# A change to a kernel

A Trainium2 kernel in raw Bass. Each change is traced through the code before it is run; then its result is given, and at the end why.

## The inputs

From the reference program:

~~~python
kernel_name = 'mk_gnn_preln_d2_gnn_r8_5fbe4b'
~~~

The reference program's inputs, by name, type and shape:

~~~text
x: float32 [1250, 512]
src: int32 [40000]
dst: int32 [40000]
edge_attr_512: float32 [40000, 512]
L0_gnn_Wm: float32 [512, 512]
L0_gnn_bm: float32 [512]
L0_gnn_Wu: float32 [512, 1024]
L0_gnn_bu: float32 [512]
L0_gnn_gamma: float32 [512]
L0_gnn_beta: float32 [512]
L1_gnn_W1: float32 [512, 1024]
L1_gnn_b1: float32 [1024]
L1_gnn_W2: float32 [1024, 512]
L1_gnn_b2: float32 [512]
L1_gnn_eps: float32 [1]
~~~

## The kernel

This version passes the check below. Parts that the changes do not touch are left out, as marked.

~~~python
from contextlib import ExitStack
import concourse.bass as bass
from concourse import mybir
F32 = mybir.dt.float32
F32R = mybir.dt.float32r
BF16 = mybir.dt.bfloat16
I32 = mybir.dt.int32
U16 = mybir.dt.uint16
ALU = mybir.AluOpType
ACT = mybir.ActivationFunctionType
AX = mybir.AxisListType
P = 128
# ... lines 13 to 16 left out
TURNS = 2
W = 22
# ... lines 19 to 25 stand in the diff
def gnn_kernel(nc, x, src, dst, edge, Wm, bm, Wu, bu, gamma, beta, W1, b1, W2, b2, eps, out):
    N, D = x.shape
    E = edge.shape[0]
    HID = W1.shape[1]
    NT = -(-N // P)
    NP = NT * P
    TAIL = N - (NT - 1) * P
    FC = D // P
    KC = HID // P
    GE = SUB * P
    NG = -(-E // GE)
    ETAIL = E - (NG - 1) * GE
    GP = NG + 1
    HB = NT
    KW = HB * W
    AW = NP + W
# ... lines 42 to 71 stand in the diff
    CONV_AT = FULL + 1
    PIECE_AT = FULL + 2
# ... lines 74 to 79 left out
    assert IN_LOOP <= 2 * NT and HAS_AT[-1] < NG and DEG_AT < OUT_AT and len(FOLD_AT) == HB - 1
    assert len(BIAS_AT) == NT and all(BIAS_AT[b] <= HAS_AT[b] for b in range(NT))
# ... lines 82 to 84 left out
    def place(name, shape, dt, offset=None):
        size = mybir.dt.size(dt)
        for n in shape[1:]:
            size *= n
        if offset is None:
            offset = at[0]
            at[0] += -(-size // 32) * 32
        return nc.alloc_sbuf_tensor_at(name, shape, dt, offset=offset), offset
# ... lines 93 to 106 stand in the diff
    bmB, _ = place("bmB", [P, FC, QUAD], F32, hh_at + 18432)
    onesP, _ = place("onesP", [P, P], F32, hh_at + 18944)
    acc, _ = place("acc", [P, NP], U16, w1_at)
    Dsum, _ = place("Dsum", [P, NP], F32, w1_at + NP * 2)
    TB = 3
    xt = [place(f"xt{i}", [P, D], F32, w1_at + i * 2048)[0] for i in range(TB)]
    PAIRS = -(-NG // 2)
    stream_at = at[0]
    ea = [place(f"ea{s}", [P, SUB, D], F32)[0] for s in range(SLOTS)]
    oneD = [place(f"oneD{s}", [P, SUB, W], F32)[0] for s in range(SUM_HOTS)]
    packed_sums = [place(f"packed_sums{s}", [P, D // 2], F32)[0] for s in range(TURNS)]
    turned_sums = [place(f"turned_sums{s}", [P, D // 2], F32)[0] for s in range(TURNS)]
    oneK = [place("oneK0", [P, 2, 2, KW, 2], BF16)[0]]
    at[0] = -(-at[0] // 64) * 64
    ARc, arc_at = place("ARc", [P, NT, 512], F32R)
    ARd, _ = place("ARd", [P, NT, 256], F32R, arc_at + NT * 256 * 4)
    AR, _ = place("AR", [P, NT, NP], F32R, stream_at)
    hid, _ = place("hid", [P, KC, NP], F32, stream_at)
# ... lines 125 to 128 left out
    dst_i, _ = place("dst_i", [P, GE], I32, arc_at + 8 * GE * 4)
    src_i, _ = place("src_i", [P, GE], I32, arc_at + 9 * GE * 4)
# ... lines 131 to 135 left out
    genE, _ = place("genE", [P, SUB, D], F32, arc_at)
# ... lines 137 to 140 left out
    rest, _ = place("rest", [P, D], F32, idx_at)
# ... lines 142 to 144 left out
    parts, _ = place("parts", [P, 2, D], F32, gen_at)
    genD, _ = place("genD", [P, SUB, P], F32, gen_at)
    genS, _ = place("genS", [P, SUB, P], BF16, gen_at + SUB * P * 4)
    genK, _ = place("genK", [P, SUB, P], BF16, gen_at + SUB * P * 6)
    idxT["hit"], _ = place("T_hit", [P, SUB, GP], F32, gen_at + SUB * P * 8)
    assert SUB * P * 8 + SUB * GP * 4 <= TB * 2048
    iotaF, _ = place("iotaF", [P, P], F32)
    iotaP, _ = place("iotaP", [P, 256, 2], BF16)
    ident, _ = place("ident", [P, P], F32)
    gammaB, _ = place("gammaB", [P, D], F32)
    buB, bu_at = place("buB", [P, D], F32)
    betaB, _ = place("betaB", [P, D], F32, bu_at)
    cbB, cb_at = place("cbB", [P, D], F32)
    b2B, _ = place("b2B", [P, D], F32, cb_at)
    pid, _ = place("pid", [P, 1], F32)
    onesF, _ = place("onesF", [P, 1], F32)
    mhalf, _ = place("mhalf", [P, NT], F32)
    bmC, _ = place("bmC", [P, FC], F32)
    b1C, _ = place("b1C", [P, KC], F32)
    epsC, epsC_at = place("epsC", [P, 1], F32)
    eps1, _ = place("eps1", [P, 1], F32)
    warm, _ = place("warm", [P, 1], F32, epsC_at)
    m4, _ = place("m4", [P, 4], F32)
    offs, _ = place("offs", [P, 4], U16)
    offrow, _ = place("offrow", [1, NG * 4], U16)
    most, _ = place("most", [P, 1], F32)
    most1_f, _ = place("most1_f", [1, 1], F32)
    most1, _ = place("most1", [1, 1], I32)
    nunc_f, _ = place("nunc_f", [1, 2], F32)
    nunc, _ = place("nunc", [1, 2], I32)
    stats, _ = place("stats", [P, NT, 6], F32)
    mv, _ = place("mv", [P, NT, 2], F32)
    mv2, _ = place("mv2", [P, NT, 2], F32)
    ve, _ = place("ve", [P, NT], F32)
    ve2, _ = place("ve2", [P, NT], F32)
    rs, _ = place("rs", [P, NT], F32)
    rs2, _ = place("rs2", [P, NT], F32)
    rs0, _ = place("rs0", [P, NT], F32)
    nb0, _ = place("nb0", [P, NT], F32)
    nb, _ = place("nb", [P, NT], F32)
    degs, _ = place("degs", [P, NT], F32)
    rdeg, _ = place("rdeg", [P, NT], F32)
    has, _ = place("has", [P, NT], F32)
    assert at[0] <= nc.sbuf_usable_end, at[0] - nc.sbuf_usable_end
    ctx = ExitStack()
    with ctx:
        ps = ctx.enter_context(nc.psum_tensor("ps", [P, 8, 512], F32))
        def sem(name):
            return ctx.enter_context(nc.semaphore(name))
        add_step = sem("add_step")
# ... lines 195 to 202 stand in the diff
        c_mm = sem("c_mm")
        cb_done = sem("cb_done")
        centered = sem("centered")
        consts = sem("consts")
# ... lines 207 to 210 left out
        ct_done = sem("ct_done")
# ... lines 212 to 249 left out
        ln0 = sem("ln0")
# ... lines 251 to 257 left out
        offs_in = sem("offs_in")
# ... lines 259 to 262 left out
        prep = sem("prep")
# ... lines 264 to 274 left out
        sums_zero = sem("sums_zero")
# ... lines 276 to 288 left out
        wu1_in = sem("wu1_in")
        wu2_in = [sem(f"wu2_in{half}") for half in range(2)]
        wuT_done = sem("wuT_done")
# ... lines 292 to 295 left out
        x_in = sem("x_in")
# ... lines 297 to 303 left out
        edge_tail = edge[(NG - 1) * GE:E, :].rearrange("(p j) d -> p j d", j=2)
        TP = ETAIL // 2
        GEN = NG * (1 + HB)
        @block.sync
        def _(sp):
            sp.wait_ge(pads_set, 2)
# ... lines 310 to 316 stand in the diff
                    sp.wait_ge(sums_done, n - SLOTS + 1)
                if n < NG - 1:
                    sp.dma_start(ea[n % SLOTS][:].rearrange("p (h j) d -> p h j d", h=2), edge_g[n]).then_inc(ea_in[n % SLOTS], 16)
                else:
                    sp.dma_start(ea[n % SLOTS][0:TP, 0:2, :], edge_tail).then_inc(ea_in[n % SLOTS], 16)
                if n == 1:
# ... lines 323 to 328 stand in the diff
                if n == SMALL_AT:
                    sp.dma_start(b1C[:], b1.rearrange("(k p) -> p k", p=P), allow_slow_non_contiguous=True).then_inc(small_in, 16)
                if n == SMALL_AT + 4:
                    sp.dma_start(epsC[:], eps.rearrange("(a d) -> a d", a=1).broadcast_to([P, 1])).then_inc(small_in, 16)
                if n == SMALL_AT + 8:
                    sp.dma_start(gammaB[:], gamma.rearrange("(a d) -> a d", a=1).broadcast_to([P, D])).then_inc(late_in, 16)
                if n == GEN_AT + 2:
                    sp.wait_ge(prep, PREP_ALL)
                    uncovered = sp.value_load(nunc[0:1, 0:1], min_val=0, max_val=2 * E)
# ... lines 338 to 348 left out
            sp.dma_start(betaB[:], beta.rearrange("(a d) -> a d", a=1).broadcast_to([P, D])).then_inc(late_in, 16)
            sp.wait_ge(deg_step, 3 + NT)
            sp.dma_start(b2B[:], b2.rearrange("(a d) -> a d", a=1).broadcast_to([P, D])).then_inc(late_in, 16)
# ... lines 352 to 365 left out
            for b in range(NT):
                rows = P if b < NT - 1 else TAIL
                sp.wait_ge(y_done, b + 1)
                sp.dma_start(out[b * P:b * P + rows, :], U[0:rows, b, :]).then_inc(stored, 16)
            sp.wait_ge(stored, 16 * NT)
        @block.gpsimd
        def _(pool):
            nc.gpsimd.memset(dst_i[:], NP - 1).then_inc(pads_set, 1)
            nc.gpsimd.memset(src_i[:], 0).then_inc(pads_set, 1)
            nc.gpsimd.iota(iotaF[:], [[1, P]], base=0, channel_multiplier=0, allow_small_or_imprecise_dtypes=True).then_inc(consts, 1)
            nc.gpsimd.iota(pid[:], [[1, 1]], base=0, channel_multiplier=1, allow_small_or_imprecise_dtypes=True).then_inc(consts, 1)
            nc.gpsimd.memset(mhalf[:], -0.5).then_inc(consts, 1)
            nc.gpsimd.memset(onesF[:], 1.0).then_inc(consts, 1)
            nc.gpsimd.memset(offs[:], 0).then_inc(consts, 1)
            nc.gpsimd.memset(X[:, NT - 1, :], 0.0).then_inc(pads_set, 1)
            nc.gpsimd.iota(iotaP[:], [[1, 256], [0, 2]], base=0, channel_multiplier=0, allow_small_or_imprecise_dtypes=True).then_inc(consts, 1)
# ... lines 382 to 386 left out
            pool.wait_ge(consts, 3)
            pool.wait_ge(ve_ready, 1)
            nc.gpsimd.tensor_tensor(rs0[:], ve[:], mhalf[:], ALU.pow).then_inc(rs_ready, 1)
            def add_sums_of(n):
# ... lines 391 to 393 left out
                for half, first in enumerate((loaded[0] & 0xFFFF, loaded[0] >> 16)):
                    first = nc.s_assert_within(first, 0, NP - 1, skip_runtime_bounds_check_because="each is the least of indices of nodes")
                    cols = aggT[:, :, bass.ds(first, W)]
                    if half == 0:
                        pool.wait_ge(turned_out, n + 1)
                    if n > 0 or half > 0:
                        pool.wait_ge(early_step, n * 2 + half)
                    sums = turned_sums[n % TURNS][:].rearrange("p (f q) -> p f q", f=FC)[:, :, half * QUAD:half * QUAD + W]
                    nc.gpsimd.tensor_tensor(cols, sums, cols, ALU.add).then_inc(early_step, 1)
            pool.wait_ge(offs_in, 16)
            pool.wait_ge(sums_zero, 1)
# ... lines 405 to 416 left out
            with pool.Fori(0, NT) as b:
                t = U[:, bass.ds(b, 1), :]
                nc.gpsimd.tensor_tensor(t, t, b2B[:].rearrange("p (a d) -> p a d", a=1), ALU.add).then_inc(res_step, 1)
                pool.wait_ge(res_step, b * 3 + 1)
                nc.gpsimd.tensor_tensor(t, t, Hh[:, bass.ds(b, 1), :].bitcast(F32), ALU.add).then_inc(res_step, 1)
                pool.wait_ge(res_step, b * 3 + 2)
                nc.gpsimd.tensor_tensor(t, t, Hl[:, bass.ds(b, 1), :].bitcast(F32), ALU.add).then_inc(res_step, 1)
        @block.scalar
# ... lines 425 to 435 stand in the diff
            def zero_counts(first, last):
                words = A16[:, first:last, :].bitcast(F32)
                nc.scalar.activation(words, iotaF[:, 0:1].rearrange("p (a b) -> p a b", a=1).broadcast_to(list(words.shape)), ACT.Copy,
# ... lines 439 to 449 stand in the diff
                    act.wait_ge(turned, n - TURNS + 1)
                nc.scalar.copy(packed_sums[n % TURNS][:], ps[:, n % 2, 0:D // 2]).then_inc(packed_out, 1)
            def turned_copy(n):
# ... lines 453 to 455 left out
                nc.scalar.copy(turned_sums[n % TURNS][:], ps[:, 2 + n % 2, 0:D // 2]).then_inc(turned_out, 1)
            def h0(b):
                if b == 0:
                    act.wait_ge(nb_ready, 1)
                nc.scalar.activation(X[:, b, :], X[:, b, :], ACT.Relu, bias=nb0[:, b:b + 1], scale=rs0[:, b:b + 1]).then_inc(h0_ready, 1)
            def transposed_h0(b):
                act.wait_ge(hT_mm, b + 1)
                nc.scalar.copy(U[:, b, :], ps[:, ASIDE_BANK["transpose", b], :]).then_inc(hT_done, 1)
            def u1_out(b):
                act.wait_ge(u1_mm, b + 1)
                nc.scalar.copy(U[:, b, :], ps[:, ASIDE_BANK["u1", b], :]).then_inc(u1_done, 1)
# ... lines 467 to 472 stand in the diff
                act.wait_ge(h0_ready, b + 1)
                nc.scalar.copy(Hh[:, b, :], X[:, b, :]).then_inc(hi0_ready, 1)
            def piece_conv(i):
# ... lines 476 to 481 left out
                    act.wait_ge(piece_mm, 2 * NT)
# ... lines 483 to 489 stand in the diff
                for b in range(NT):
                    if U_AT[b][FC - 1] == n - 1:
                        u1_out(b)
                if n < EARLY:
# ... lines 494 to 507 stand in the diff
                        h0(b)
# ... lines 509 to 513 left out
            nc.scalar.activation(eps1[:], epsC[:], ACT.Copy, bias=1.0).then_inc(eps_ready, 1)
# ... lines 515 to 519 left out
            large = act.value_load(most1[0:1, 0:1], min_val=0, max_val=E + P)
# ... lines 521 to 527 left out
            def full_conv(c):
                nc.scalar.copy(AR[:, c, :], A16[:, c, 0:NP]).then_inc(conv, 1)
            def h0_again(b):
# ... lines 531 to 533 left out
                nc.scalar.activation(h0t[b % TB][:], xt[b % TB][:], ACT.Relu, bias=nb0[:, b:b + 1], scale=rs0[:, b:b + 1]).then_inc(h0t_ready, 1)
# ... lines 535 to 537 left out
            def h1(b):
                act.wait_ge(nb2_ready, b + 1)
                act.wait_ge(piece_mm, 2 * NT + b + 1)
                nc.scalar.activation(X[:, b, :], U[:, b, :], ACT.Relu, bias=nb[:, b:b + 1], scale=rs2[:, b:b + 1]).then_inc(h1_ready, 1)
            def h1_high(b):
                act.wait_ge(h1_ready, b + 1)
                nc.scalar.copy(Hh[:, b, :], X[:, b, :]).then_inc(hi1_ready, 1)
            def h1T(b):
                act.wait_ge(h1T_mm, b + 1)
                act.wait_ge(c_mm, b + 1)
                nc.scalar.activation(aggT[:, :, b * P:(b + 1) * P], ps[:, 6 + b % 2, :].rearrange("p (f n) -> p f n", f=FC),
                                     ACT.Copy, scale=eps1[:, 0:1]).then_inc(h1T_done, 1)
# ... lines 550 to 562 left out
            def hidden(start, cols, n):
                for k in range(KC):
                    act.wait_ge(hid_mm, n * KC + k + 1)
                    nc.scalar.activation(hid[:, k, bass.ds(start, cols)], ps[:, CHUNK_BANK[k % 4], 0:cols], ACT.Relu,
                                         bias=b1C[:, k:k + 1]).then_inc(hid_done, 1)
            with act.Fori(0, NQ - 1) as q:
                hidden(q * 512, 512, q)
            hidden(QS[-1][0], N - QS[-1][0], NQ - 1)
        @block.vector
        def _(dve):
            V = nc.vector
            count = [0]
            def step(ins):
                count[0] += 1
                ins.then_inc(prep, 1)
                dve.wait_ge(prep, count[0])
            V.memset(ps[:, 0:2, 0:256], 0.0).then_inc(banks_zero, 1)
            dve.wait_ge(consts, 2)
            V.tensor_scalar(ident[:], iotaF[:], pid[:, 0:1], None, ALU.is_equal).then_inc(ident_ready, 1)
            dve.wait_ge(idx_in, 64)
            G = slice(0, NG)
            def halves(t):
# ... lines 585 to 601 stand in the diff
            step(V.tensor_reduce(m4[G, 2:3], big[G, :], AX.X, ALU.add))
            step(V.tensor_copy(offs[G, 2:3], m4[G, 2:3]))
            assert count[0] == PREP_OFFS
# ... lines 605 to 612 left out
            def sums_hots(n):
                if n >= SUM_HOTS:
                    dve.wait_ge(sums_done, n - SUM_HOTS + 1)
                n1 = idxT["srel"][:, :, n:n + 1].broadcast_to([P, SUB, W])
                V.tensor_tensor(oneD[n % SUM_HOTS][:], iotaF[:, 0:W].rearrange("p (a n) -> p a n", a=1).broadcast_to([P, SUB, W]), n1,
# ... lines 618 to 636 left out
            def add_counts(m, half, first):
                cols = A16[:, :, bass.ds(first, W)]
                if half == 0:
                    dve.wait_ge(counts_done, m + 1)
                if m > 0 or half > 0:
                    dve.wait_ge(add_step, m * 2 + half)
                V.tensor_tensor(cols, ps[:, 4 + m % 2, half * KW:(half + 1) * KW].rearrange("p (h w) -> p h w", w=W), cols, ALU.add).then_inc(add_step, 1)
            def turn_blocks(n):
# ... lines 645 to 649 left out
                V.transpose(turned_sums[n % TURNS][:], ps[:, n % 2, 0:D // 2]).then_inc(blocks_turned, 1)
            def add_sums_of(n, half, first):
                cols = aggT[:, :, bass.ds(first, W)]
# ... lines 653 to 659 left out
                V.tensor_tensor(cols, sums, cols, ALU.add).then_inc(sum_step, 1)
            def bias_out():
                dve.wait_ge(ct_mm, FC + 1)
                V.tensor_copy(cbB[:], ps[:, ASIDE_BANK["product", FC], :]).then_inc(cb_done, 1)
            def add_bias(b):
# ... lines 665 to 667 left out
                V.tensor_tensor(U[:, b, :], U[:, b, :], buB[:], ALU.add).then_inc(bu_added, 1)
            def low_h0(b):
                dve.wait_ge(hi0_ready, b + 1)
                dve.wait_ge(hT_mm, b + 1)
                V.tensor_tensor(Hl[:, b, :], X[:, b, :], Hh[:, b, :].bitcast(F32), ALU.subtract).then_inc(low0_ready, 1)
            def fold(c):
                if c > 1:
                    dve.wait_ge(fold_step, c - 1)
                here = A16[:, c, 0:NP]
# ... lines 677 to 680 left out
                V.tensor_tensor(Dsum[:] if c == HB - 1 else acc[:], before, here, ALU.add).then_inc(fold_step, 1)
            def degrees():
                dve.wait_ge(deg_mm, 1)
                V.tensor_reduce(most1_f[0:1, 0:1], ps[0:1, DEG_BANK, 256:256 + P], AX.X, ALU.max).then_inc(most_ready, 1)
# ... lines 685 to 690 left out
            def has_bias(b):
# ... lines 692 to 695 left out
                V.scalar_tensor_tensor(U[:, b, :], cbB[:], has[:, b:b + 1], U[:, b, :], ALU.mult, ALU.add).then_inc(deg_step, 1)
            def piece_out(q, f):
                start, cols = QS[q]
                part = aggT[:, f, start:start + cols]
                V.tensor_tensor(part, ps[:, 4 + f, 0:cols], part, ALU.add).then_inc(agg_done, 1)
# ... lines 701 to 703 left out
            dve.wait_ge(consts, 6)
# ... lines 705 to 709 left out
                key_hots(p)
                source_hots(p)
# ... lines 712 to 727 stand in the diff
                if n > EARLY:
                    turn_blocks(n - 1)
# ... lines 730 to 732 left out
                for m in COUNTS[n]:
# ... lines 734 to 738 left out
                    elif ahead < PAIRS:
# ... lines 740 to 743 left out
                if n == OUT_AT:
# ... lines 745 to 748 left out
                    dve.wait_ge(agg_done, FC)
                if n > EARLY:
                    for half in range(2):
                        add_sums_of(n - 1, half, sum_first[half])
                if n < len(MOMENTS):
# ... lines 754 to 762 stand in the diff
                    bias_out()
                for b in range(NT):
                    if HH_AT[b] == n:
                        low_h0(b)
                for c in range(1, HB):
                    if FOLD_AT[c - 1] == n:
                        fold(c)
                if n == FOLD_AT[-1] + 1:
                    dve.wait_ge(fold_step, HB - 1)
                    V.tensor_reduce(most[:], Dsum[:], AX.X, ALU.max).then_inc(fold_step, 1)
# ... lines 773 to 780 left out
                if n == GEN_AT:
                    dve.wait_ge(add_step, COUNTED[n] * 2)
                    uncovered = dve.value_load(nunc[0:1, 0:1], min_val=0, max_val=2 * E)
                    with dve.If(uncovered > 0):
                        dve.wait_ge(early_step, n * 2)
                        V.tensor_scalar(valid[G, :], dst_f[G, :], 1.0, None, ALU.add).then_inc(gen_prep, 1)
                        V.memset(idxT["hit"][:], 0.0).then_inc(gen_out, 1)
                        dve.wait_ge(gen_prep, 1)
                        V.tensor_tensor(big[G, :], valid[G, :], big[G, :], ALU.mult).then_inc(gen_prep, 1)
                        dve.wait_ge(gen_prep, 2)
                        V.tensor_scalar(big[G, :], big[G, :], 1.0, None, ALU.subtract).then_inc(gen_prep, 1)
# ... lines 792 to 798 left out
                        with dve.Fori(0, NT) as b:
                            with dve.Fori(0, NG) as g:
# ... lines 801 to 805 left out
                                V.tensor_tensor(aggT[:, :, bass.ds(b * P, P)], ps[:, 7, :].rearrange("p (f n) -> p f n", f=FC),
                                                aggT[:, :, bass.ds(b * P, P)], ALU.add).then_inc(gen_add, 1)
                                dve.wait_ge(gen_add, b * GEN + g + 1)
                            with dve.Fori(0, HB) as h:
                                V.tensor_scalar(idxT["hit"][:, :, 0:NG], idxT["hi"][:, :, 0:NG], 0.0, None, ALU.is_equal).then_inc(gen_step, 1)
                                with dve.Fori(0, NG) as g:
                                    dve.wait_ge(gen_step, b * (2 * HB + 2) + h * 2 + 1)
# ... lines 813 to 837 left out
            def extra(layer):
                done = layer * NX * NT
                with dve.Fori(0, NX) as q:
                    with dve.Fori(0, NT) as c:
                        cols = bass.ds(q * XW, XW)
# ... lines 843 to 848 left out
                        for f in range(FC):
                            part = aggT[:, f, cols]
                            last = V.tensor_tensor(part, ps[:, CHUNK_BANK[f], 0:XW], part, ALU.add)
# ... lines 852 to 858 left out
            def packed(first):
                return ps[:, first:first + 2, :].rearrange("p k (g n) -> p (k g) n", g=2)
            def add_sums(products, start):
                part = aggT[:, :, start:start + products.shape[-1]]
                return V.tensor_tensor(part, products, part, ALU.add)
            def update(b):
                dve.wait_ge(c_mm, b + 1)
                V.scalar_tensor_tensor(tt[b % TB][:], ps[:, 2 + b % 2, :], rdeg[:, b:b + 1], U[:, b, :], ALU.mult, ALU.add).then_inc(t_ready, 1)
            def add_h0(b):
                dve.wait_ge(g_ready, b + 1)
                dve.wait_ge(h0t_ready, b + 1)
                V.tensor_tensor(tt[b % TB][:], tt[b % TB][:], h0t[b % TB][:], ALU.add).then_inc(o_sum, 1)
            def o_moments(b):
                dve.wait_ge(o_sum, b + 1)
                V.bn_stats(stats[:, b, :], tt[b % TB][:]).then_inc(o_stats, 1)
            def o_moments2(b):
                dve.wait_ge(o_stats, b + 1)
                V.bn_aggr(mv[:, b, :], stats[:, b, :]).then_inc(o_aggr, 1)
            def o_variance(b):
                dve.wait_ge(o_aggr, b + 1)
                V.tensor_scalar(ve[:, b:b + 1], mv[:, b, 1:2], EPS, None, ALU.add).then_inc(ve1_ready, 1)
            def center(b):
                dve.wait_ge(o_aggr, b + 1)
                V.scalar_tensor_tensor(tt[b % TB][:], tt[b % TB][:], mv[:, b, 0:1], gammaB[:], ALU.subtract, ALU.mult).then_inc(centered, 1)
            def add_beta(b):
                dve.wait_ge(h0t_ready, b + 1)
                V.tensor_tensor(xt[b % TB][:], xt[b % TB][:], betaB[:], ALU.add).then_inc(xb_ready, 1)
            def add_x(b):
# ... lines 887 to 889 left out
                V.scalar_tensor_tensor(U[:, b, :], tt[b % TB][:], rs[:, b:b + 1], xt[b % TB][:], ALU.mult, ALU.add).then_inc(x1_ready, 1)
            def x1_moments(b):
                dve.wait_ge(x1_ready, b + 1)
                V.bn_stats(stats[:, b, :], U[:, b, :]).then_inc(x1_stats, 1)
            def x1_moments2(b):
                dve.wait_ge(x1_stats, b + 1)
                V.bn_aggr(mv2[:, b, :], stats[:, b, :]).then_inc(x1_aggr, 1)
            def x1_variance(b):
                dve.wait_ge(x1_aggr, b + 1)
                V.tensor_scalar(ve2[:, b:b + 1], mv2[:, b, 1:2], EPS, None, ALU.add).then_inc(ve2_ready, 1)
            def shift(b):
                dve.wait_ge(rs2_ready, b + 1)
                V.scalar_tensor_tensor(nb[:, b:b + 1], mv2[:, b, 0:1], -1.0, rs2[:, b:b + 1], ALU.mult, ALU.mult).then_inc(nb2_ready, 1)
            def low_h1(b):
                dve.wait_ge(hi1_ready, b + 1)
                dve.wait_ge(h1T_mm, b + 1)
                V.tensor_tensor(Hl[:, b, :], X[:, b, :], Hh[:, b, :].bitcast(F32), ALU.subtract).then_inc(split1, 1)
            dve.wait_ge(late_in, 48)
            dve.wait_ge(deg_step, 3 + NT)
            STEPS = [(update, 0), (center, 2), (add_h0, 1), (add_x, 2), (o_moments, 1), (shift, 3), (x1_moments, 2), (add_beta, 1), (o_moments2, 1),
                     (x1_moments2, 2), (o_variance, 1), (x1_variance, 2), (low_h1, 4)]
# ... lines 911 to 922 stand in the diff
                        part = aggT[:, f:f + 2, 0:512]
                        last = V.tensor_tensor(part, ps[:, CHUNK_BANK[f]:CHUNK_BANK[f] + 2, :], part, ALU.add)
                    last.then_inc(rst_done, 1)
                    continue
                add_sums(products, start).then_inc(rst_done, 1)
# ... lines 928 to 931 left out
            for b in range(NT):
# ... lines 933 to 935 left out
                V.tensor_tensor(U[0:rows, b, :], ps[0:rows, 6 + b % 2, :], U[0:rows, b, :], ALU.add).then_inc(y_done, 1)
        @block.tensor
        def _(pe):
            T = nc.tensor
            pe.wait_ge(ident_ready, 1)
# ... lines 941 to 959 stand in the diff
                    last.then_inc(ct_mm, 1)
            def bias_parts():
                pe.wait_ge(bmB_done, 3)
                for m in range(FC):
                    last = T.matmul(ps[m * QUAD:(m + 1) * QUAD, ASIDE_BANK["product", FC], :], bmB[:, m, :], Wu2T[:, m, :], start=True, stop=True)
                last.then_inc(bm_mm, 1)
            def bias_product():
                pe.wait_ge(bm_out, 1)
                T.matmul(ps[:, ASIDE_BANK["product", FC], :], onesP[:], bm_parts[:], start=True, stop=True).then_inc(ct_mm, 1)
            def transpose_indices(mine, to, ready):
                for j in range(SUB):
                    cols = slice((j // 2) * (GE // 2) + j % 2, (j // 2 + 1) * (GE // 2), 2)
                    last = T.transpose(ps[:, to, j * GP:j * GP + NG], mine[0:NG, cols], ident[0:NG, 0:NG])
# ... lines 973 to 984 stand in the diff
            def sums(n):
# ... lines 986 to 990 left out
                elif n >= 2:
                    pe.wait_ge(blocks_turned, n - 1 - EARLY)
                if n < EARLY:
                    for j in range(2):
                        for g in range(2):
                            for q in range(2):
# ... lines 997 to 999 left out
                                last = T.matmul(to.rearrange("p (c d) -> p c d", c=2), oneD[h][:, g * 2 + j, :], data,
# ... lines 1001 to 1020 left out
            def turn(n):
# ... lines 1022 to 1024 left out
                for c in range(2):
                    last = T.transpose(ps[:, 2 + n % 2, c * P:(c + 1) * P], packed_sums[n % TURNS][:, c * P:(c + 1) * P], ident[:])
                last.then_inc(turned, 1)
            def degree_products():
                pe.wait_ge(fold_step, HB)
                T.transpose(ps[0:1, DEG_BANK, 256:256 + P], most[:], ident[:])
                for d in range(NT):
                    last = T.matmul(ps[:, DEG_BANK, 384 + d:385 + d], Dsum[:, d * P:(d + 1) * P], onesF[:, 0:1], start=True, stop=True)
                last.then_inc(deg_mm, 1)
            def transpose_h0(b):
                pe.wait_ge(h0_ready, b + 1)
                for f in range(FC):
# ... lines 1037 to 1042 stand in the diff
                    quarter.then_inc(u1_mm, 1)
            def bank_free(what):
                kind, k = what
                if kind == "product" and k < FC:
                    pe.wait_ge(ct_done, k + 1)
                elif kind == "product":
# ... lines 1049 to 1054 stand in the diff
                order = ASIDE_ORDER.index((kind, k))
# ... lines 1056 to 1066 stand in the diff
                if chunk == "A":
# ... lines 1068 to 1074 stand in the diff
                    for what in ASIDE_ORDER[-2:]:
                        bank_free(what)
                if q == 0:
                    pe.wait_ge(low0_ready, c + 1)
# ... lines 1079 to 1085 stand in the diff
                        pe.wait_ge(add_step, 2 * NG)
# ... lines 1087 to 1093 stand in the diff
            for n in range(NG):
                sums(n)
# ... lines 1096 to 1099 left out
                for m in COUNTS[n]:
                    counts(m)
                for b in range(NT):
# ... lines 1103 to 1111 stand in the diff
                    aside(*ASIDE[n])
                if n == GEN_AT:
                    pe.wait_ge(prep, PREP_ALL)
                    uncovered = pe.value_load(nunc[0:1, 0:1], min_val=0, max_val=2 * E)
                    with pe.If(uncovered > 0):
                        for what in ASIDE_ORDER[:ASIDE_ORDER.index(ASIDE[max(k for k in ASIDE if k < GEN_AT)]) + 1][-2:]:
                            bank_free(what)
                        pe.wait_ge(gen_prep, 3)
                        for q, mine in enumerate((hi_f, big)):
                            transpose_indices(mine, 6 + q, gen_turned)
                        pe.wait_ge(gen_out, 3)
                        T.sem_inc(gen_mm, 1)
# ... lines 1124 to 1154 left out
            with pe.If(large > COUNT_MAX):
                pe.wait_ge(sum_step, 2 * (NG - EARLY))
                pe.wait_ge(agg_done, 2 * FC)
                extra(0)
            def times_A(b, chunk):
                pe.wait_ge(split1, b + 1)
                pe.wait_ge(conv, b + 1)
                start, cols = NODES[chunk]
# ... lines 1163 to 1270 left out
~~~

## The check

Each version is built for the chip and then run in the instruction-level simulator with its race detector on. The run must end, and the outputs must be finite and agree with the reference within bounds. A version can fail by a data race, a semaphore race, a deadlock, NaN or inf, wrong values, a read of memory that it has not written, or a refusal by the build. The simulator fills memory that was never written with NaN and refuses most reads of bytes that still belong to an earlier tile. The race detector takes semaphore waits and drains, with what follows from them, as order. Queue order serves between TensorE's matmuls and transposes, except in the row-tile case below; on another engine it does not order a compute instruction's write after an earlier compute instruction's read, whatever the distance. It also counts as data races, when nothing orders them, two engines on one PSUM bank and 32-partition quadrant, reads included; two matmuls from different row tiles of one tiling mode into one bank and quadrant; and two Pool instructions in which different Q7 cores both read or both write the same 16 partitions, the cores being counted from each operand's start partition. A wait on an engine's compute instruction covers its earlier compute instructions. Most reads of SBUF or PSUM bytes last written under another tensor's name are refused, padding included.

## Change 1, to the kernel above

~~~diff
--- before.py
+++ after.py
@@ -19,7 +19,7 @@
 QUAD = 32
 EPS = 1e-5
 COUNT_MAX = 4096
-PREP_SPANS = 4
+PREP_FIRSTS = 3
 PREP_KEYS = 11
 PREP_OFFS = 15
 PREP_ALL = 17
@@ -42,30 +42,33 @@
     SWD = NP + QUAD
     QS = [(0, 512), (512, 512), (1024, 256)]
     NQ = len(QS)
+    LAST = N - QS[-1][0]
     XW = 256
     NX = NP // XW
     WU_ORDER = list(range(FC, 2 * FC)) + list(range(FC))
     assert ETAIL % 2 == 0 and ETAIL <= GE // 2 and D == GE and FC == 4 and sum(n for _, n in QS) == NP
     assert len(QS) == 3 and QS[2][1] * 2 == 512 and KW <= 256 and NT == 10
-    EAGER = 2
-    MOMENTS = [(0, 3), (3, 6), (6, NT)]
+    EAGER = FC - 1
+    MOMENTS = [(0, 3), (3, 5)]
+    BY_ACT = slice(5, NT)
     COUNTED = [min(NG, (4 * (n + 1) + 2) // 3) for n in range(NG)]
     COUNTS = [list(range(COUNTED[n - 1] if n else 0, COUNTED[n])) for n in range(NG)]
     FULL = COUNTED.index(NG)
-    PRODUCT_AT = {k: (k - EAGER) * 2 for k in range(EAGER, FC)}
-    BIAS_PRODUCT_AT = [48, 51]
-    H0_AT = list(range(4, 4 + NT))
-    T_AT = [5, 6, 9, 12] + list(range(15, 15 + 6 * (NT - 4), 6))
-    QUARTERS = [n for n in range(7, FULL) if len(COUNTS[n]) == 1 or (n % 6 == 0 and 12 < n < 48) or n == 54]
+    LATE_PRODUCT_AT = [0, 1]
+    WU1_AT = [2, 3, 4, 5]
+    BIAS_PRODUCT_AT = [51, 57]
+    H0_AT = list(range(5, 5 + NT))
+    T_AT = [6, 7, 9, 12] + list(range(15, 15 + 6 * (NT - 4), 6))
+    QUARTERS = [n for n in range(8, FULL) if len(COUNTS[n]) == 1 or (n % 6 == 0 and 12 < n)]
     U_AT = [QUARTERS[b * FC:(b + 1) * FC] for b in range(NT)]
     HH_AT = [FULL + b for b in range(NT)]
-    ASIDE = {PRODUCT_AT[k]: ("product", k) for k in PRODUCT_AT} | {BIAS_PRODUCT_AT[0]: ("product", FC)}
+    ASIDE = {LATE_PRODUCT_AT[0]: ("product", EAGER), BIAS_PRODUCT_AT[0]: ("product", FC)} | {n: ("wu1", j) for j, n in enumerate(WU1_AT)}
     ASIDE |= {T_AT[b]: ("transpose", b) for b in range(NT)} | {U_AT[b][0]: ("u1", b) for b in range(NT)}
     ASIDE_ORDER = [("product", k) for k in range(EAGER)] + [ASIDE[n] for n in sorted(ASIDE)]
     ASIDE_BANK = {what: 6 + n % 2 for n, what in enumerate(ASIDE_ORDER)}
     GEN_AT = U_AT[4][FC - 1]
     SMALL_AT = 16
-    assert len(ASIDE) == FC + 1 - EAGER + 2 * NT and not set(QUARTERS) & set(T_AT + BIAS_PRODUCT_AT) and len(QUARTERS) == FC * NT and QUARTERS[-1] < FULL and GEN_AT + 1 == U_AT[5][0]
+    assert len(ASIDE) == 2 + FC + 2 * NT and len(QUARTERS) == FC * NT and QUARTERS[-1] < FULL and GEN_AT + 1 in ASIDE
     assert all(T_AT[b] + 2 <= U_AT[b][0] for b in range(NT)) and GEN_AT not in ASIDE
     EARLY = FULL + 1
     FOLD_AT = [EARLY] + list(range(EARLY, EARLY + HB - 2))
@@ -93,14 +96,15 @@
     X, x_at = place("X", [P, NT, D], F32)
     Hl, _ = place("Hl", [P, NT, D], F32R, x_at)
     Hh, hh_at = place("Hh", [P, NT, D], F32R)
-    U, _ = place("U", [P, NT, D], F32)
+    U, u_at = place("U", [P, NT, D], F32)
     A16, a16_at = place("A16", [P, HB, AW], U16)
     aggT, agg_at = place("aggT", [P, FC, SWD], F32)
     Wu1T, w1_at = place("Wu1T", [P, FC, D], F32)
     CT, _ = place("CT", [P, FC, D], F32)
     W1s, _ = place("W1s", [P, FC, HID], F32, w1_at)
     W2s, _ = place("W2s", [P, KC, D], F32, a16_at)
-    WuN, _ = place("WuN", [P, FC, 2 * D], F32, agg_at)
+    Wu2N, _ = place("Wu2N", [P, FC, D], F32, agg_at)
+    Wu1N, _ = place("Wu1N", [P, FC, D], F32, u_at)
     WmN, _ = place("WmN", [P, FC, D], F32, hh_at)
     Wu2T, _ = place("Wu2T", [P, FC, D], F32, hh_at + 8192)
     bm_parts, _ = place("bm_parts", [P, D], F32, hh_at + 16384)
@@ -195,8 +199,12 @@
         agg_done = sem("agg_done")
         banks_zero = sem("banks_zero")
         bm_in = sem("bm_in")
+        beyond_in = sem("beyond_in")
         bm_mm = sem("bm_mm")
         bm_out = sem("bm_out")
+        x_sums = sem("x_sums")
+        x_means = sem("x_means")
+        x_squares = sem("x_squares")
         bmB_done = sem("bmB_done")
         bu_added = sem("bu_added")
         bu_in = sem("bu_in")
@@ -310,7 +318,6 @@
             for t, a in ((dst_i, dst), (src_i, src)):
                 sp.dma_start(t[0:NG - 1, :], a[0:(NG - 1) * GE].rearrange("(g e) -> g e", e=GE)).then_inc(idx_in, 16)
                 sp.dma_start(t[NG - 1:NG, 0:ETAIL], a[(NG - 1) * GE:E].rearrange("(g e) -> g e", g=1)).then_inc(idx_in, 16)
-            sp.dma_start(WuN[:, :, 0:D], Wu[:, 0:D].rearrange("(o p) i -> p o i", p=P)).then_inc(wu1_in, 16)
             sp.dma_start(WmN[:], Wm.rearrange("(m p) i -> p m i", p=P)).then_inc(wm_in, 16)
             for n in range(NG):
                 if n >= SLOTS:
@@ -323,6 +330,7 @@
                     sp.wait_ge(pads_set, 3)
                     sp.dma_start(X[:, 0:NT - 1, :], x[0:(NT - 1) * P, :].rearrange("(b p) d -> p b d", p=P)).then_inc(x_in, 16)
                     sp.dma_start(X[0:TAIL, NT - 1, :], x[(NT - 1) * P:N, :]).then_inc(x_in, 16)
+                    sp.dma_start(Wu1N[:], Wu[:, 0:D].rearrange("(o p) i -> p o i", p=P)).then_inc(wu1_in, 16)
                     sp.dma_start(bmC[:], bm.rearrange("(m p) -> p m", p=P), allow_slow_non_contiguous=True).then_inc(bm_in, 16)
                 if n == SLOTS - 1:
                     sp.dma_start(buB[:], bu.rearrange("(a d) -> a d", a=1).broadcast_to([P, D])).then_inc(bu_in, 16)
@@ -425,11 +433,14 @@
         def _(act):
             for half in range(2):
                 cols = slice(D + half * D // 2, D + (half + 1) * D // 2)
-                act.dma_start(WuN[:, :, cols], Wu[:, cols].rearrange("(o p) i -> p o i", p=P)).then_inc(wu2_in[half], 16)
+                act.dma_start(Wu2N[:, :, half * D // 2:(half + 1) * D // 2], Wu[:, cols].rearrange("(o p) i -> p o i", p=P)).then_inc(wu2_in[half], 16)
             def wuT(n):
                 k = WU_ORDER[n]
                 act.wait_ge(wuT_mm, n + 1)
-                nc.scalar.copy(Wu1T[:, k, :] if k < FC else Wu2T[:, k - FC, :], ps[:, 6 + n % 2, :]).then_inc(wuT_done, 1)
+                if k < FC:
+                    nc.scalar.copy(Wu1T[:, k, :], ps[:, ASIDE_BANK["wu1", k], :]).then_inc(wuT_done, 1)
+                else:
+                    nc.scalar.copy(Wu2T[:, k - FC, :], ps[:, 6 + n % 2, :]).then_inc(wuT_done, 1)
             def product_out(k):
                 act.wait_ge(ct_mm, k + 1)
                 nc.scalar.copy(CT[:, k, :], ps[:, ASIDE_BANK["product", k], :]).then_inc(ct_done, 1)
@@ -439,11 +450,12 @@
                                      scale=0.0).then_inc(counts_zero, 1)
             act.wait_ge(consts, 1)
             zero_counts(0, HB // 2)
-            for n in range(2 * FC):
+            for n in range(FC):
                 wuT(n)
-            act.wait_ge(prep, PREP_OFFS)
-            act.dma_start(offrow[:].rearrange("a (g k) -> a g k", k=4), offs[0:NG, :]).then_inc(offs_in, 16)
-            zero_counts(HB // 2, HB)
+            offs_row = offrow[:].rearrange("a (g k) -> a g k", k=4)
+            act.wait_ge(prep, PREP_FIRSTS)
+            act.dma_start(offs_row[:, :, 0:2], offs[0:NG, 0:2]).then_inc(offs_in, 16)
+            nc.scalar.activation(aggT[:], iotaF[:, 0:1].rearrange("p (a b) -> p a b", a=1).broadcast_to([P, FC, SWD]), ACT.Copy, scale=0.0).then_inc(sums_zero, 1)
             def packed_copy(n):
                 act.wait_ge(sums_done, n + 1)
                 if n >= TURNS:
@@ -467,6 +479,14 @@
             def bias_parts_out():
                 act.wait_ge(bm_mm, 1)
                 nc.scalar.copy(bm_parts[:], ps[:, ASIDE_BANK["product", FC], :]).then_inc(bm_out, 1)
+            def sums_of_x():
+                act.wait_ge(x_in, 32)
+                for b in range(*BY_ACT.indices(NT)):
+                    nc.scalar.activation(U[:, b, :], X[:, b, :], ACT.Copy, accum_out=stats[:, b, 0:1]).then_inc(x_sums, 1)
+            def squares_of_x():
+                act.wait_ge(x_means, 1)
+                for b in range(*BY_ACT.indices(NT)):
+                    nc.scalar.activation(U[:, b, :], X[:, b, :], ACT.Square, bias=stats[:, b, 1:2], accum_out=stats[:, b, 2:3]).then_inc(x_squares, 1)
             def high_h0(b):
                 if b == 0:
                     act.wait_ge(ct_mm, FC + 1)
@@ -483,7 +503,9 @@
                 start, cols = QS[q]
                 nc.scalar.copy((ARd if q == 2 else ARc)[:, c, :], A16[:, c, start:start + cols]).then_inc(piece_ready, 1)
             product_out(0)
-            nc.scalar.activation(aggT[:], iotaF[:, 0:1].rearrange("p (a b) -> p a b", a=1).broadcast_to([P, FC, SWD]), ACT.Copy, scale=0.0).then_inc(sums_zero, 1)
+            act.wait_ge(prep, PREP_OFFS)
+            act.dma_start(offs_row[:, :, 2:4], offs[0:NG, 2:4]).then_inc(beyond_in, 16)
+            zero_counts(HB // 2, HB)
             for k in range(1, EAGER):
                 product_out(k)
             for n in range(NG):
@@ -494,14 +516,19 @@
                     packed_copy(n)
                 if 0 < n <= EARLY:
                     turned_copy(n - 1)
-                for k in PRODUCT_AT:
-                    if PRODUCT_AT[k] + 1 == n - 1:
-                        product_out(k)
-                if BIAS_PRODUCT_AT[0] == n - 1:
+                if n == 0:
+                    sums_of_x()
+                if n - 1 == LATE_PRODUCT_AT[1]:
+                    product_out(EAGER)
+                if n == 2:
+                    squares_of_x()
+                if n - 1 == BIAS_PRODUCT_AT[0]:
                     bias_parts_out()
                 if n - 1 in ASIDE:
                     kind, k = ASIDE[n - 1]
-                    if kind == "transpose":
+                    if kind == "wu1":
+                        wuT(FC + k)
+                    elif kind == "transpose":
                         transposed_h0(k)
                 for b in range(NT):
                     if H0_AT[b] == n:
@@ -585,17 +612,17 @@
                 return t[G, :].rearrange("g (h p) -> g h p", h=2)
             step(V.tensor_copy(dst_f[G, :], dst_i[G, :]))
             step(V.tensor_reduce(m4[G, 0:2], halves(dst_f), AX.X, ALU.min))
+            dve.wait_ge(consts, 5)
+            step(V.tensor_copy(offs[G, 0:2], m4[G, 0:2]))
+            assert count[0] == PREP_FIRSTS
             step(V.tensor_tensor(halves(srel), halves(dst_f), m4[G, 0:2].rearrange("g (h a) -> g h a", a=1).broadcast_to([NG, 2, GE // 2]), ALU.subtract))
             step(V.tensor_scalar(hi_f[G, :].bitcast(I32), src_i[G, :], 7, None, ALU.logical_shift_right))
-            assert count[0] == PREP_SPANS
             step(V.tensor_scalar(src_i[G, :], src_i[G, :], P - 1, None, ALU.bitwise_and))
             step(V.tensor_copy(hi_f[G, :], hi_f[G, :].bitcast(I32)))
             step(V.scalar_tensor_tensor(key[G, :], hi_f[G, :], float(W), srel[G, :], ALU.mult, ALU.add))
             step(V.tensor_scalar(tmpf[G, :], srel[G, :], float(W), 4096.0, ALU.is_ge, ALU.mult))
             step(V.tensor_tensor(key[G, :], key[G, :], tmpf[G, :], ALU.add))
             step(V.tensor_copy(lo_f[G, :], src_i[G, :]))
-            dve.wait_ge(consts, 5)
-            step(V.tensor_copy(offs[G, 0:2], m4[G, 0:2]))
             assert count[0] == PREP_KEYS
             step(V.tensor_scalar(valid[G, :], dst_f[G, :], float(N), None, ALU.is_lt))
             step(V.scalar_tensor_tensor(big[G, :], srel[G, :], float(W), valid[G, :], ALU.is_ge, ALU.mult))
@@ -712,16 +739,24 @@
             def x_moments(first, last):
                 for b in range(first, last):
                     V.bn_stats(stats[:, b, :], X[:, b, :]).then_inc(ln0, 1)
+            def x_means_by_act():
+                dve.wait_ge(x_sums, NT - BY_ACT.start)
+                V.tensor_scalar(stats[:, BY_ACT, 1], stats[:, BY_ACT, 0], -1.0 / D, None, ALU.mult).then_inc(x_means, 1)
+                V.tensor_scalar(mv[:, BY_ACT, 0], stats[:, BY_ACT, 0], 1.0 / D, None, ALU.mult).then_inc(ln0, 1)
             def x_variances():
-                dve.wait_ge(ln0, NT)
-                for b in range(NT):
+                dve.wait_ge(ln0, BY_ACT.start)
+                for b in range(BY_ACT.start):
                     V.bn_aggr(mv[:, b, :], stats[:, b, :]).then_inc(ln0, 1)
-                dve.wait_ge(ln0, 2 * NT)
+                dve.wait_ge(x_squares, NT - BY_ACT.start)
+                V.tensor_scalar(mv[:, BY_ACT, 1], stats[:, BY_ACT, 2], 1.0 / D, None, ALU.mult).then_inc(ln0, 1)
+                dve.wait_ge(ln0, 2 * BY_ACT.start + 2)
                 V.tensor_scalar(ve[:], mv[:, :, 1], EPS, None, ALU.add).then_inc(ve_ready, 1)
+            def uncovered_edges():
+                dve.wait_ge(beyond_in, 16)
+                step(V.tensor_reduce(nunc_f[0:1, 0:1], offrow[:].rearrange("a (g k) -> a k g", k=4)[:, 2, :], AX.X, ALU.add))
+                step(V.tensor_copy(nunc[0:1, 0:1], nunc_f[0:1, 0:1]))
+                assert count[0] == PREP_ALL
             dve.wait_ge(offs_in, 16)
-            step(V.tensor_reduce(nunc_f[0:1, 0:1], offrow[:].rearrange("a (g k) -> a k g", k=4)[:, 2, :], AX.X, ALU.add))
-            step(V.tensor_copy(nunc[0:1, 0:1], nunc_f[0:1, 0:1]))
-            assert count[0] == PREP_ALL
             dve.wait_ge(counts_zero, 2)
             count_first, sum_first = offsets(0), None
             for n in range(NG):
@@ -754,9 +789,13 @@
                     if n == 0:
                         dve.wait_ge(x_in, 32)
                     x_moments(*MOMENTS[n])
-                if n == len(MOMENTS) - 1:
+                if n == 1:
+                    x_means_by_act()
+                if n == 3:
                     x_variances()
-                if n == len(MOMENTS):
+                if n == 6:
+                    uncovered_edges()
+                if n == 4:
                     dve.wait_ge(rs_ready, 1)
                     V.scalar_tensor_tensor(nb0[:], mv[:, :, 0], -1.0, rs0[:], ALU.mult, ALU.mult).then_inc(nb_ready, 1)
                 if n - 1 == BIAS_PRODUCT_AT[1]:
@@ -911,12 +950,12 @@
             for k in range(NT + 5):
                 if k == 5:
                     dve.wait_ge(piece_mm, 3 * NT)
-                    add_sums(packed(0), QS[2][0]).then_inc(agg_done, 1)
+                    add_sums(packed(0)[:, :, 0:LAST], QS[2][0]).then_inc(agg_done, 1)
                 for work, lag in STEPS:
                     if 0 <= k - lag < NT:
                         work(k - lag)
             dve.wait_ge(h1T_done, NT)
-            for n, (products, start) in enumerate(((None, 0), (packed(2), QS[1][0]), (packed(6), QS[1][0] + 256), (packed(2), QS[2][0]))):
+            for n, (products, start) in enumerate(((None, 0), (packed(2), QS[1][0]), (packed(6), QS[1][0] + 256), (packed(2)[:, :, 0:LAST], QS[2][0]))):
                 dve.wait_ge(rst_mm, n + 1)
                 if n == 0:
                     for f in (0, 2):
@@ -941,19 +980,20 @@
             def transpose_wu(n):
                 k = WU_ORDER[n]
                 for o in range(FC):
-                    last = T.transpose(ps[:, 6 + n % 2, o * P:(o + 1) * P], WuN[:, o, k * P:(k + 1) * P], ident[:])
+                    if k < FC:
+                        last = T.transpose(ps[:, ASIDE_BANK["wu1", k], o * P:(o + 1) * P], Wu1N[:, o, k * P:(k + 1) * P], ident[:])
+                    else:
+                        last = T.transpose(ps[:, 6 + n % 2, o * P:(o + 1) * P], Wu2N[:, o, (k - FC) * P:(k - FC + 1) * P], ident[:])
                 last.then_inc(wuT_mm, 1)
-            for n in range(2 * FC):
+            for n in range(FC):
                 if n == 0 or n == FC // 2:
                     pe.wait_ge(wu2_in[n // (FC // 2)], 16)
-                if n == FC:
-                    pe.wait_ge(wu1_in, 16)
                 if n >= 2:
                     pe.wait_ge(wuT_done, n - 1)
                 transpose_wu(n)
             def product(k, first=0, count=FC):
-                if k < 2:
-                    pe.wait_ge(wuT_done, 2 * FC - 1 + k)
+                if k == 0:
+                    pe.wait_ge(wuT_done, FC)
                 for m in range(first, first + count):
                     last = T.matmul(ps[:, ASIDE_BANK["product", k], :], WmN[:, m, k * P:(k + 1) * P], Wu2T[:, m, :], start=m == 0, stop=m == FC - 1)
                 if first + count == FC:
@@ -973,12 +1013,12 @@
                 last.then_inc(ready, 1)
             pe.wait_ge(wm_in, 16)
             product(0)
+            product(1)
             pe.wait_ge(prep, PREP_KEYS)
             for q, mine in enumerate((srel, key, lo_f)):
                 transpose_indices(mine, 2 + q, idxT_mm)
-            for k in range(1, EAGER):
-                if k >= 2:
-                    pe.wait_ge(ct_done, k - 1)
+            for k in range(2, EAGER):
+                pe.wait_ge(ct_done, k - 1)
                 product(k)
             pe.wait_ge(idxT_done, 3)
             pe.wait_ge(banks_zero, 1)
@@ -1037,6 +1077,8 @@
                     last = T.transpose(ps[:, ASIDE_BANK["transpose", b], f * P:(f + 1) * P], X[:, b, f * P:(f + 1) * P], ident[:])
                 last.then_inc(hT_mm, 1)
             def u1(b, f):
+                if b == 0:
+                    pe.wait_ge(wuT_done, 2 * FC)
                 pe.wait_ge(hT_done, b + 1)
                 quarter = T.matmul(ps[:, ASIDE_BANK["u1", b], :], U[:, b, f * P:(f + 1) * P], Wu1T[:, f, :], start=f == 0, stop=f == FC - 1)
                 if f == FC - 1:
@@ -1049,6 +1091,8 @@
                     pe.wait_ge(cb_done, 1)
                 elif kind == "transpose":
                     pe.wait_ge(hT_done, k + 1)
+                elif kind == "wu1":
+                    pe.wait_ge(wuT_done, FC + k + 1)
                 else:
                     pe.wait_ge(u1_done, k + 1)
             def aside(kind, k):
@@ -1056,11 +1100,15 @@
                 if order >= 2:
                     bank_free(ASIDE_ORDER[order - 2])
                 if kind == "product" and k < FC:
-                    product(k, 0, 2)
+                    product(k, 0, FC // 2)
                 elif kind == "product":
                     bias_parts()
                 elif kind == "transpose":
                     transpose_h0(k)
+                elif kind == "wu1":
+                    if k == 0:
+                        pe.wait_ge(wu1_in, 16)
+                    transpose_wu(FC + k)
                 else:
                     u1(k, 0)
             def bank(chunk, f, cols):
@@ -1068,7 +1116,7 @@
                     return ps[:, CHUNK_BANK[f], 0:cols]
                 first = {"B": 2, "C": 6, "E": 2, "D": 0}[chunk]
                 return ps[:, first + f // 2, (f % 2) * 256:(f % 2) * 256 + cols]
-            NODES = {"A": QS[0], "D": QS[2], "E": QS[2], "B": (QS[1][0], 256), "C": (QS[1][0] + 256, 256)}
+            NODES = {"A": QS[0], "D": (QS[2][0], LAST), "E": (QS[2][0], LAST), "B": (QS[1][0], 256), "C": (QS[1][0] + 256, 256)}
             def piece(i):
                 q, c = PIECES[i]
                 if c == 0 and q == 0:
@@ -1079,7 +1127,7 @@
                 if c == 0 and q == 2:
                     pe.wait_ge(sum_step, 2 * (NG - EARLY))
                 pe.wait_ge(piece_ready, i + 1)
-                start, cols = QS[q]
+                start, cols = NODES["D"] if q == 2 else QS[q]
                 for f in range(FC):
                     rows = slice(f * P, (f + 1) * P)
                     if c == 0 and q == 0 and f < 2:
@@ -1087,7 +1135,7 @@
                     if c == 0 and q == 1:
                         pe.wait_ge(agg_done, f + 1)
                     to = bank("D", f, cols) if q == 2 else ps[:, 4 + f, 0:cols]
-                    here = (ARd if q == 2 else ARc)[:, c, :]
+                    here = (ARd if q == 2 else ARc)[:, c, 0:cols]
                     T.matmul(to, Hh[:, c, rows], here, start=c == 0 and (q < 2 or f % 2 == 0), stop=False)
                     last = T.matmul(to, Hl[:, c, rows], here, start=False, stop=c == NT - 1 and (q < 2 or f % 2 == 1))
                 last.then_inc(piece_mm, 1)
@@ -1103,9 +1151,8 @@
                     for f in range(1, FC):
                         if U_AT[b][f] == n:
                             u1(b, f)
-                for k in PRODUCT_AT:
-                    if PRODUCT_AT[k] + 1 == n:
-                        product(k, 2, 2)
+                if n == LATE_PRODUCT_AT[1]:
+                    product(EAGER, FC // 2, FC // 2)
                 if n == BIAS_PRODUCT_AT[1]:
                     bias_product()
                 if n in ASIDE:
~~~

### Trace

1. What the diff alters, in order.
- Constants: `PREP_FIRSTS = 3`; `EAGER` becomes 3; `MOMENTS` covers blocks 0 to 4 and `BY_ACT` 5 to 9. `LATE_PRODUCT_AT`, `WU1_AT`, `BIAS_PRODUCT_AT`, `H0_AT`, `T_AT` and `QUARTERS` are reset, and with them `U_AT`, `ASIDE`, `ASIDE_ORDER` and `ASIDE_BANK` (banks 6 and 7).
- Placement: `WuN` splits into `Wu2N` at `agg_at` and `Wu1N` at `u_at`.
- Semaphores: `beyond_in`, `x_sums`, `x_means`, `x_squares`.
- SP: the Wu1 load moves to n == 1.
- ScalarE: four early `wuT`, four late ones; two `offrow` DMAs; aggT zeroed earlier; sums and squares of x.
- VectorE: firsts copied earlier; ScalarE's moments merged; nunc at n == 6; last chunk cut to `LAST`.
- TensorE: four early transposes; `wu1` asides at n = 2 to 5; late product 3; `u1` wait; chunk widths.

2. Constants. `COUNTED[n]` is (4n + 6) // 3: 2, 3, 4, 6, 7, 8, 10, 11, 12, 14, 15, 16, 18, 19, 20 for n = 0 to 14. `COUNTS[n]` therefore has two entries at n = 3, 6, 9, 12 and one at 8, 10, 11, 13, 14. `QUARTERS` starts at 8 and adds a multiple of 6 only where `12 < n`, so it begins 8, 10, 11, 13, 14, 16, 17, 18, 19, 20. Its fortieth entry is 56, consistent with a `FULL` of 57 or 58, which the earlier 40-entry list also needs. `U_AT[0]` is [8, 10, 11, 13], `U_AT[1]` is [14, 16, 17, 18], `U_AT[4]` ends at 32. `GEN_AT + 1` is 33, which is `T_AT[7]`, and `ASIDE` has 2 + 4 + 20 distinct keys. The changed assertions hold.

3. Placement. `Wu1N` is 4 * 512 * 4 = 8192 bytes at `u_at`, that is U[:, 0:4]. ScalarE's dumps go to U[:, 5:10], from byte 10240 up, so they are disjoint. `transposed_h0(0)` later writes U[:, 0] after `act.wait_ge(hT_mm, b + 1)`, an increment of a TensorE transpose queued behind all `wu1` transposes; that wait orders those reads. `Wu2N` is read by four early transposes, and ScalarE has waited `wuT_mm` up to 4 before it zeroes aggT.

4. Moments. Is the count of `ln0` right? Five `bn_stats` and one mean make 6 before `x_variances`; five `bn_aggr` and one variance make 12, and `dve.wait_ge(ln0, 2 * BY_ACT.start + 2)` asks 12. The stats column 1 holds minus the mean, so Square with that bias gives the centred squares, scaled by 1/D. The U dumps are rewritten by `squares_of_x` only after `x_means`, which follows `x_sums` >= 5. X is overwritten by `h0` only after `nb_ready`, which follows `x_squares` through `ve_ready` and `rs_ready`. Ordered.

5. Index path. Three steps precede `PREP_FIRSTS`: copy, min, copy to offs. The other steps still reach 11 and 15, and `uncovered_edges` adds two for 17. The first DMA reads offs columns 0:2 while VectorE later writes column 2, so bytes differ; nunc waits `beyond_in`. PE's load at n = 32 waits `PREP_ALL`, which VectorE reaches at n = 6.

6. Aside banks. `aside` does `if order >= 2: bank_free(ASIDE_ORDER[order - 2])`, so each aside waits for the previous user of its own bank. With three eager products the order is: products 0, 1, 2 at positions 0 to 2; product 3 (n = 0) at 3; wu1 0 to 3 (n = 2 to 5) at 4 to 7; transpose 0 (n = 6) at 8; transpose 1 (n = 7) at 9; u1 0 (n = 8) at 10; transpose 2 (n = 9) at 11; transpose 3 (n = 12) at 12.

7. First trips. Product 3 waits `ct_done` 2, which comes before ScalarE's loop. wu1 0 waits `ct_done` 3, also before it. wu1 1 at n = 3 waits `ct_done` 4, given by `product_out(EAGER)` at ScalarE's n = 2 after TensorE's second half at n = 1. wu1 2 and 3 wait `wuT_done` 5 and 6, transposes 0 and 1 wait 7 and 8, from ScalarE's n = 3 to 6. All are earlier work. u1 0 waits `hT_done` 1 from ScalarE's n = 7 for transpose 0. Transpose 2 at n = 9 waits `hT_done` 2, from ScalarE's n = 8. These go through.

8. Does transpose 3 at n = 12 go through? Position 12 is bank 6, as is position 10, u1 0. `bank_free(("u1", 0))` reaches the last branch, `pe.wait_ge(u1_done, k + 1)`, so TensorE waits `u1_done` >= 1. `u1_done` is raised in `u1_out(0)`, after `act.wait_ge(u1_mm, b + 1)`. `u1_mm` is raised only under `if f == FC - 1:`, in `u1(0, 3)`. The loop line `if U_AT[b][f] == n:` issues that quarter at n = 13. At n = 12 only quarters 0, 1 and 2 (n = 8, 10, 11) have been issued.

9. Could another increment satisfy the wait? The printed code increments `u1_done` only in `u1_out`, and for b = 0 ScalarE calls it when `U_AT[0][3] == n - 1`, at n = 14. TensorE executes its stream in order, so the wait at n = 12 stands before the matmul that would release it. In the version before, `U_AT[0]` was [7, 8, 10, 11], so the group closed before n = 12. The retained `T_AT[b] + 2 <= U_AT[b][0]` assertion checks a transpose against its own block and does not see this.

10. Remaining places. u1 1 ends at 18, before u1 2 at 19 needs its bank. `NODES["D"]`, `NODES["E"]` and VectorE's `[:, :, 0:LAST]` agree in width. Nothing found there changes the order of events.

11. Weighing. The moments, overlays and index DMAs close by named waits. The aside schedule does not: TensorE is expected to stop at n = 12 waiting on ScalarE's copy of a product whose last quarter TensorE has yet to issue. This holds on every schedule. The forecast is a hang.

Verdict before the run: it deadlocks (chance of passing: 3 in 100).

### Result

The version deadlocked.

~~~text
DeadlockException: Deadlock detected!
simulate(): machine quiescent with 5 timeline(s) still parked — deadlock:
  Core 0: PE waits for ACT, ACT waits for PE.
  The program has branches, so an instruction said to be still to come may never run.
  Core 0: PE is stuck at I-6167 (EventSemaphore, just before kernel.py:1077): u1_done (Sem191) is 0 and must be >= 1. ACT I-1841 (TensorCopy, kernel.py:478) would add 1, but comes 6 instructions after I-1832, where ACT is stuck; 9 more instructions would add to it.
  Core 0: ACT is stuck at I-1832 (EventSemaphore, just before kernel.py:463): sums_done (Sem184) is 13 and must be >= 14. PE I-6182 (Matmult, kernel.py:1040) would add 1, but comes 13 instructions after I-6167, where PE is stuck; 65 more instructions would add to it.
  Core 0: DVE is stuck at I-3000 (EventSemaphore, just before kernel.py:670): counts_done (Sem118) is 18 and must be >= 19. PE I-6193 (Matmult, kernel.py:1058) would add 1, but comes 21 instructions after I-6167, where PE is stuck; 60 more instructions would add to it.
  Core 0: PL is stuck at I-691 (EventSemaphore, just before kernel.py:410): turned_out (Sem188) is 12 and must be >= 13. ACT I-1836 (TensorCopy, kernel.py:468) would add 1, but comes 3 instructions after I-1832, where ACT is stuck; 46 more instructions would add to it.
  Core 0: SP is stuck at I-205 (DMACopy, kernel.py:326): sums_done (Sem184) is 13 and must be >= 14. PE I-6182 (Matmult, kernel.py:1040) would add 1, but comes 13 instructions after I-6167, where PE is stuck; 65 more instructions would add to it.
~~~

## Trying a fix

Step 8 found it: PE I-6167 is the wait for `u1_done` >= 1 before transpose 3 at n = 12, and ACT I-1832, short of `sums_done` 14, stands before the `u1_out(0)` copy. Transposes 2 and 3 have to precede group 0, at 8 and 9, with its quarters at 10 to 13.

~~~diff
--- before.py
+++ after.py
@@ -59,6 +59,6 @@
     BIAS_PRODUCT_AT = [51, 57]
     H0_AT = list(range(5, 5 + NT))
-    T_AT = [6, 7, 9, 12] + list(range(15, 15 + 6 * (NT - 4), 6))
-    QUARTERS = [n for n in range(8, FULL) if len(COUNTS[n]) == 1 or (n % 6 == 0 and 12 < n)]
+    T_AT = [6, 7, 8, 9] + list(range(15, 15 + 6 * (NT - 4), 6))
+    QUARTERS = [n for n in range(10, FULL) if len(COUNTS[n]) == 1 or n % 6 == 0]
     U_AT = [QUARTERS[b * FC:(b + 1) * FC] for b in range(NT)]
     HH_AT = [FULL + b for b in range(NT)]
~~~

Positions 10 and 11 become transposes 2 and 3, and 12 is group 0, which waits for `hT_done` 3 from ScalarE's n = 9. Group 0 ends at 13, before transpose 4 at 15 needs its bank. Dropping 8 and adding 12 keeps 40 quarters and leaves groups 1 to 9 where they were. The `h0` activations for blocks 2 and 3, at 7 and 8, are early enough. The chief risk is a race or a refused read later on, which the hang hid. Chance of passing: 77 in 100.

The patched version passed the check.

The run confirms the schedule through to the end; no chip ran the patched version. The patch cures the fault and drops no wait. It gives up group 0's start at n = 8, now 10, and any slot between transposes 1, 2 and 3. "have to precede group 0" is too strong: before the change, group 0 at [7, 8, 10, 11] closed ahead of transpose 3 at 12. The assertion on `T_AT[b] + 2` still checks no bank's previous user.

## Why change 1 failed

An aside may be issued only after the last quarter of its bank's previous user, since `bank_free` waits for a copy-out that this quarter releases. The rule comes from the code and the run. Before the change `QUARTERS` started at 7, so u1 0 closed at n = 11, ahead of transpose 3; no assertion protected that. The waits are real semaphores in each engine's own instruction stream, so a chip would hang too (not run).

The trace in hindsight. Steps 8 and 9 decided it, and both hold. The message places ScalarE one stage before the `u1_out(0)` that step 9 puts at n = 14. The numbers of steps 2, 6 and 7 stand on a recount, including the 40 entries ending at 56. The stop at n = 12 confirms that the bank waits of step 7 let the earlier asides through. The failing run said nothing on the later schedule of step 10; the patched version, which leaves groups 1 to 9 in place, ran through it and passed.

To carry over. When slots of an in-order engine are rescheduled and each slot waits for the bank's previous user, check for every slot that the user's last instruction, not only its first, is issued before that wait.
